# A change to a kernel

A Trainium2 kernel in Tile for eight cores. Each change is traced through the code before it is run; then its result is given, and at the end why.

## The inputs

From the reference program:

~~~python
kernel_name = 'mk_conv_preact_d1_conv_nchw384_9683d1'
_drawn_inputs = setup_float32
def setup_float32(seed: int = 0):
    np.random.seed(seed)
    _w = jnp.asarray
    def _rec_inputs():
        import jax
        import jax.numpy as jnp
        _gk = jax.random.key(0)
        x = -0.0002221 + 1 * jax.random.normal(jax.random.fold_in(_gk, 1), (16, 384, 64, 64), jnp.float32)
        return x
    x = _rec_inputs()
    def _L0_conv_setup():
        import jax, jax.numpy as jnp
        import numpy as np
        DIM = 384
        HEAD_DIM = 32
        NUM_HEADS = DIM // HEAD_DIM
        DOWN = 2
        EPS = 1e-12
        def conv1x1(x, w, b):
            y = jnp.einsum('oc,bchw->bohw', w, x)
            if b is not None:
                y = y + b[None, :, None, None]
            return y
        key = jax.random.key(0)
        ks = jax.random.split(key, 7)
        s = 1.0 / np.sqrt(DIM)
        x = jax.random.normal(ks[0], (16, DIM, 64, 64), dtype=jnp.float32)
        qk_w = jax.random.normal(ks[1], (2 * DIM, DIM), dtype=jnp.float32) * s
        qk_b = jax.random.normal(ks[2], (2 * DIM,), dtype=jnp.float32) * 0.02
        v_w = jax.random.normal(ks[3], (DIM, DIM), dtype=jnp.float32) * s
        v_b = jax.random.normal(ks[4], (DIM,), dtype=jnp.float32) * 0.02
        proj_w = jax.random.normal(ks[5], (DIM, DIM), dtype=jnp.float32) * s
        proj_b = jax.random.normal(ks[6], (DIM,), dtype=jnp.float32) * 0.02
        temperature = jnp.ones((NUM_HEADS, 1, 1), dtype=jnp.float32)
        return {'x': x, 'qk_w': qk_w, 'qk_b': qk_b, 'v_w': v_w, 'v_b': v_b, 'proj_w': proj_w, 'proj_b': proj_b, 'temperature': temperature}
    _L0_conv_all = _L0_conv_setup()
    _L0_conv_in = {k: v for k, v in _L0_conv_all.items() if k in ('qk_w', 'qk_b', 'v_w', 'v_b', 'proj_w', 'proj_b', 'temperature', )}
    del _L0_conv_all
    return {
        "x": x,
        "L0_conv_qk_w": _L0_conv_in["qk_w"],
        "L0_conv_qk_b": _L0_conv_in["qk_b"],
        "L0_conv_v_w": _L0_conv_in["v_w"],
        "L0_conv_v_b": _L0_conv_in["v_b"],
        "L0_conv_proj_w": _L0_conv_in["proj_w"],
        "L0_conv_proj_b": _L0_conv_in["proj_b"],
        "L0_conv_temperature": _L0_conv_in["temperature"],
    }
def setup_float32(seed=0):
    import zlib
    import numpy as np
    out = dict(_drawn_inputs(seed))
    spreads = {'L0_conv_temperature': (1.0, 0.6)}
    factors = {'L0_conv_qk_w': 36.521, 'L0_conv_qk_b': 64.0, 'L0_conv_v_b': 22.959}
    for name, (base, spread) in spreads.items():
        noise = np.random.default_rng([zlib.crc32(name.encode()), seed]).standard_normal(out[name].shape)
        drawn = base * np.exp(spread * noise) if base else spread * noise
        out[name] = jnp.asarray(drawn.astype(out[name].dtype))
    for name, factor in factors.items():
        out[name] = (out[name] * factor).astype(out[name].dtype)
    return out
def setup_inputs():
    return {k: jnp.asarray(v).astype(jnp.bfloat16) for k, v in setup_float32(0).items()}
~~~

## The kernel

This version passes the check below. Parts that the changes do not touch are left out, as marked.

~~~python
from concourse import bass, mybir
from concourse.libnrt import ArmIdentity, PhysicalAddress
from concourse.replica_groups import get_dma_mask_from_physical
BF = mybir.dt.bfloat16
F32 = mybir.dt.float32
ALU = mybir.AluOpType
AF = mybir.ActivationFunctionType
AX = mybir.AxisListType
ET = mybir.EngineType
C = 384
KC = 3
UPX = 1024
NU = 4
NB = 2
NPIX = 4096
NDS = 1024
FLOOR = (1e-12 / 32.0) ** 2
def input_shard_spec():
    return {"x": (("core_a", "core_b", "hbm"), None, None, None)}
def _arm_table():
    table = {}
    for k in range(512):
        arm = ArmIdentity(k, n=512)
        table[(arm.node_id_4, arm.logical)] = arm.pa
    return table
def kernel(tc, ins, outs):
# ... lines 27 to 42 left out
    ):
        recv = [
            [rp.tile([128, 2, KC, 512], BF, name=f"recv_{s}_{j}") for j in range(2)]
            for s in range(1, 8)
        ]
        def ps(name, tag, shape=(128, 512), dt=F32):
            return psp.tile(list(shape), dt, name=name, tag=tag, bufs=1)
# ... lines 50 to 53 left out
        ) as cc:
# ... lines 55 to 57 left out
            first_tile = pp.tile([128, 2, KC, 256], BF, name="x_first")
            for b in range(NB):
# ... lines 60 to 62 left out
                for j, n in enumerate(cuts):
# ... lines 64 to 66 left out
                    else:
                        t = pp.tile([128, n // h, KC, h], BF, name=f"x_{b}_{j}")[:]
# ... lines 69 to 71 left out
            def halves(b):
                out_ = []
                for t, px, n in pieces[b]:
                    h = min(n, 512)
                    out_ += [(t[:, j], px + j * h, h) for j in range(n // h)]
                return out_
            wqk = pp.tile([128, 6, C], BF, name="wqk")
            wv = pp.tile([128, KC, C], BF, name="wv")
            pw = pp.tile([128, KC, C], BF, name="pw")
            bcol = pp.tile([128, 2 * KC], BF, name="bcol")
            vbc = pp.tile([128, KC], BF, name="vbc")
            pbc = pp.tile([128, KC], BF, name="pbc")
            tcol = pp.tile([128, KC], BF, name="tcol")
            def load_x(b):
                for ap, px, n in sorted(halves(b), key=lambda h: (h[2] == 256, h[1])):
                    nc.sync.dma_start(out=ap, in_=xv[b][:, :, px : px + n])
# ... lines 88 to 101 left out
            ident = pp.tile([128, 128], BF, name="ident")
            indt = pp.tile([128, KC, 32], F32, name="indt")
            indTt = pp.tile([128, C], BF, name="indTt")
            gst = [pp.tile([128, 2, 2], BF, name=f"gs{b}") for b in range(NB)]
            first_y = pp.tile([128, 2, KC, 256], BF, name="y_first")
            ones = pp.tile([128, 512], BF, name="ones")
            negs = pp.tile([128, 128], BF, name="negs")
            xT = pp.tile([128, 2 * NU, 400], BF, name="xT")
            adiag = pp.tile([128, KC, 128], BF, name="adiag")
            wqkT = [pp.tile([128, KC, C], BF, name=f"ws{q}") for q in range(2)]
            T01 = [pp.tile([128, KC, 2, 9], F32, name=f"T{b}") for b in range(NB)]
            tkd = pp.tile([128, KC, 128], BF, name="tkd")
            tk2 = pp.tile([128, KC, 128], BF, name="tk2")
            tqr = pp.tile([128, 128], BF, name="tqr")
            tcm = pp.tile([128, KC + 1, KC], BF, name="tcm")
            tq2 = pp.tile([128, 128], BF, name="tq2")
            pTs = pp.tile([128, KC, C], BF, name="pTs")
            mask = pp.tile([128, 4, 32], F32, name="mask")
            indb = pp.tile([128, 32], BF, name="indb")
            onesf = pp.tile([128, 1], F32, name="onesf")
# ... lines 122 to 139 left out
            tcs = pp.tile([128, KC], F32, name="tcs")
            def make_indicators():
                nc.gpsimd.memset(indt[:], 1.0 / (12 * NPIX))
                nc.gpsimd.affine_select(
                    out=indt[:], in_=indt[:], compare_op=ALU.is_ge, fill=0.0,
                    base=0, pattern=[[128, KC], [-12, 32]], channel_multiplier=1,
                )
                nc.gpsimd.affine_select(
                    out=indt[:], in_=indt[:], compare_op=ALU.is_ge, fill=0.0,
                    base=11, pattern=[[-128, KC], [12, 32]], channel_multiplier=-1,
                )
                nc.gpsimd.tensor_scalar(indb[:], indt[:, 2, :], 12.0 * NPIX, None, ALU.mult)
            pbf = pp.tile([128, KC], F32, name="pbf")
            def make_indicators_t():
                nc.gpsimd.memset(indTt[:], 1.0)
                nc.gpsimd.affine_select(
                    out=indTt[:], in_=indTt[:], compare_op=ALU.is_ge, fill=0.0,
                    base=0, pattern=[[1, C]], channel_multiplier=-12,
                )
                nc.gpsimd.affine_select(
                    out=indTt[:], in_=indTt[:], compare_op=ALU.is_ge, fill=0.0,
                    base=11, pattern=[[-1, C]], channel_multiplier=12,
                )
            def warm(n, tag, cols=512):
                t = ps("warm", tag)
                for _ in range(n):
                    nc.tensor.matmul(
                        t[:, 0:cols], lhsT=ones[:, 0:128], rhs=ones[:, 0:cols], start=True, stop=True
                    )
            def copy(eng, out_, in_):
                if eng is nc.scalar:
                    nc.scalar.copy(out_, in_)
                else:
                    eng.tensor_copy(out_, in_)
            def batch(b):
                first = b == 0
                sml = nc.gpsimd if first else nc.vector
                V = nc.vector
                T = T01[b]
# ... lines 179 to 182 left out
                G = [ps(f"G{k}", f"A{k}") for k in range(KC)]
                srow = ps("srow", "C0")
                rows = [
                    wp.tile([128, KC, 256], BF, name=f"rows{i}", tag="rows", bufs=3)
# ... lines 187 to 192 left out
                def square(i, k, piece=None):
# ... lines 194 to 196 left out
                    junk = wp.tile([128, 512], BF, name=tag, tag=tag, bufs=2 if on_pool else 1)
                    for j, (ap, off, n) in enumerate(spans[proc[i]]):
# ... lines 199 to 205 left out
                        elif on_act:
                            nc.scalar.activation(dst, src, AF.Square, accum_out=acc)
                        else:
                            V.scalar_tensor_tensor(
                                out=dst, in0=src, scalar=1.0, in1=src,
                                op0=ALU.mult, op1=ALU.mult, accum_out=acc,
                            )
                def square_sum(i):
                    for j in range(2 if i == last else 4):
                        nc.tensor.matmul(
                            sqp[:, 0:32], lhsT=sqs[i][:, j * 128 : j * 128 + 128], rhs=indb[:],
                            start=(i == 0 and j == 0), stop=(i == last and j == 1), skip_group_check=True,
                        )
                def row_add(i):
                    for j, (ap, off, n) in enumerate(spans[proc[i]]):
                        rv = ap.rearrange("p k (r a w) -> p k r a w", a=2, w=64)
                        for k in range(KC):
# ... lines 223 to 225 left out
                            if i < last:
                                V.tensor_tensor(dst, rv[:, k, :, 0], rv[:, k, :, 1], ALU.add)
                            else:
                                V.scalar_tensor_tensor(
                                    out=dst, in0=rv[:, k, :, 0], scalar=1.0, in1=rv[:, k, :, 1],
                                    op0=ALU.mult, op1=ALU.add, accum_out=T[:, k, 0, 1 + j : 2 + j],
                                )
                def transp(i):
                    tp = tps[i] = ps(f"tp{i}", f"B{i % 2}")
                    for k in range(KC):
                        v = rows[i][:, k, :].rearrange("p (w e) -> p e w", e=2)
                        for j in range(2):
                            nc.tensor.matmul(
                                tp[:, k * 128 : (k + 1) * 128], lhsT=v[:, j], rhs=ident[:],
                                start=(j == 0), stop=(j == 1),
                            )
                def gram(i):
                    st, sp = i == 0, i >= 2 * NU - 2
                    skip = i == 2 * NU - 1
                    for k in range(KC):
                        nc.tensor.matmul(
                            G[k][:, k * 128 : C], lhsT=xT[:, i, k * 128 : (k + 1) * 128],
                            rhs=xT[:, i, k * 128 : C], start=st, stop=sp, skip_group_check=skip,
                        )
                        nc.tensor.matmul(
                            sqp[:, 32 + k : 33 + k], lhsT=xT[:, i, k * 128 : (k + 1) * 128],
                            rhs=xT[:, i, C : C + 1],
                            start=(st and k == 0 and not first), stop=(sp and k == KC - 1),
                            skip_group_check=True,
                        )
                    if not skip:
                        row_sums(i)
                def row_sums(i):
                    nc.tensor.matmul(
                        srow[:, 0:C], lhsT=negs[:], rhs=xT[:, i, 0:C], start=(i == 0), stop=(i == last)
                    )
                wT = [None] * KC
                def w_transpose(k, os=range(6)):
                    if wT[k] is None:
                        wT[k] = ps(f"wT{k}", ("B0", "B1", "D0")[k], (128, 2 * C), BF)
                    for o in os:
                        nc.tensor.transpose(
                            wT[k][:, o * 128 : (o + 1) * 128], wqk[:, o, k * 128 : (k + 1) * 128], ident[:]
                        )
                for i in range(2 * NU):
                    row_add(i)
                    transp(i)
                    if i == last:
                        for j in range(len(spans[proc[i]])):
                            for k in range(KC):
                                square(i, k, j)
                            if j == 0:
                                copy(nc.scalar, xT[:, i - 1, 0:C], tps[i - 1][:, 0:C])
                    else:
                        for k in range(KC):
                            square(i, k)
                        if i > 0:
                            copy(V, xT[:, i - 1, 0:C], tps[i - 1][:, 0:C])
                    if i > 0:
                        if first:
                            square_sum(i - 1)
                            if i == last:
                                square_sum(last)
                        gram(i - 1)
                if first:
                    make_indicators_t()
                    nc.gpsimd.tensor_scalar(tcs[:], tcol[:], float(2**30), None, ALU.mult)
                    nc.gpsimd.tensor_copy(pbf[:], pbc[:])
                copy(V, xT[:, last, 0:C], tps[last][:, 0:C])
                V.tensor_copy(T[:, :, 0, 0], sqp[:, 32:35])
                if first:
                    sqc = wp.tile([128, 32], F32, name="sqc", tag="sqc", bufs=1)
                    V.tensor_copy(sqc[:], sqp[:, 0:32])
                row_sums(last)
                gp = ps("gp", "D0")
                for k in range(KC):
                    nc.tensor.matmul(
# ... lines 303 to 305 left out
                    )
                if first:
                    nc.tensor.matmul(
                        gp[0:32, 17:18], lhsT=sqc[:], rhs=onesf[:], start=False, stop=True,
                        skip_group_check=True,
                    )
                gram(last)
                w_transpose(0)
                w_transpose(1)
                srow_sb = wp.tile([128, C], F32, name="srow_sb", tag="srow_sb")
                nc.scalar.copy(srow_sb[:], srow[:, 0:C])
                gs = wp.tile([32, 4], F32, name="gs", tag="gs", bufs=2)
                V.tensor_reduce(gs[:, 0:2], gp[0:32, 0:18].rearrange("p (a b) -> p a b", a=2), AX.X, ALU.add)
# ... lines 319 to 324 left out
                sc = wp.tile([128, KC], F32, name="sc", tag="sc", bufs=2)
# ... lines 326 to 330 left out
                wraw = wp.tile([128, C], BF, name="wraw", tag="wraw", bufs=1)
                nc.scalar.copy(wraw[:], wT[0][:, C : 2 * C])
                Gc = wp.tile([128, KC, C], BF, name="Gc", tag="Gc", bufs=1)
                def centre(k):
                    V.scalar_tensor_tensor(
                        out=Gc[:, k, k * 128 : C], in0=srow_sb[:, k * 128 : C], scalar=sc[:, k : k + 1],
                        in1=G[k][:, k * 128 : C], op0=ALU.mult, op1=ALU.add,
                    )
                centre(0)
                bp = ps("bp", "D1")
                for k in range(KC):
                    nc.tensor.matmul(
                        bp[:, 4 * k : 4 * k + 4], lhsT=indTt[:, k * 128 : (k + 1) * 128],
                        rhs=gst[b][:].rearrange("p a b -> p (a b)"),
                        start=True, stop=True,
                    )
                w_transpose(2)
                low = ps("low", "C0", (128, 2 * C), BF)
                if first:
                    for e in range(KC):
                        nc.tensor.transpose(
                            low[:, C + e * 128 : C + (e + 1) * 128], wv[:, e, 256:384], ident[:]
                        )
                nc.tensor.transpose(low[:, 0:128], Gc[:, 0, 128:256], ident[:])
                nc.tensor.transpose(low[:, 128:256], Gc[:, 0, 256:384], ident[:])
                mr = wp.tile([128, KC, 2], F32, name="mr", tag="mr", bufs=2)
                V.tensor_reduce(
# ... lines 358 to 361 left out
                def w_scale(eng, part, k):
                    src = wraw[:] if (part, k) == (1, 0) else wT[k][:, part * C : (part + 1) * C]
                    if eng is nc.scalar:
                        nc.scalar.activation(ws[part][:, k, :], src, AF.Copy, scale=mr[:, k, 1:2])
                    else:
                        V.tensor_scalar(ws[part][:, k, :], src, mr[:, k, 1:2], None, ALU.mult)
                uf = wp.tile([128, KC], F32, name="uf", tag="uf", bufs=2)
                ub = wp.tile([128, KC], BF, name="ub", tag="ub", bufs=2)
                sml.tensor_scalar(uf[:], sc[:], 1.0 / NPIX, None, ALU.mult)
                nm = wp.tile([128, KC, 2], BF, name="nm", tag="nm", bufs=2)
                nf = wp.tile([128, KC], F32, name="nf", tag="nf", bufs=2)
                sml.tensor_scalar(nf[:], mr[:, :, 0], -1.0, None, ALU.mult)
                sml.tensor_copy(nm[:, :, 0], nf[:])
                sml.tensor_tensor(nm[:, :, 1], nf[:], nm[:, :, 0], ALU.subtract)
                H = [wp.tile([128, KC, C], BF, name=f"H{p}", tag=f"H{p}", bufs=1) for p in range(2)]
                E = [wp.tile([128, KC, C], BF, name=f"E{p}", tag=f"E{p}", bufs=1) for p in range(2)]
                hp = [None, None]
                def h_one(part, k, c):
                    nc.tensor.matmul(
                        hp[part][c][:, 0:C], lhsT=Gc[:, k, c * 128 : (c + 1) * 128],
                        rhs=ws[part][:, k, :], start=(k == 0), stop=(k == KC - 1),
                    )
                def h0_col(c):
                    for k in range(c + 1):
                        nc.tensor.matmul(
                            hp[0][c][:, 0:C], lhsT=Gh[:, c, :] if k == c else Gc[:, k, c * 128 : (c + 1) * 128],
                            rhs=ws[0][:, k, :], start=(k == 0), stop=(k == c),
                        )
                def h_evac(part, c, eng):
                    if eng is nc.scalar:
                        nc.scalar.activation(H[part][:, c, :], hp[part][c][:, 0:C], AF.Copy, scale=(2 - part) / 16384)
                    else:
                        V.tensor_scalar(H[part][:, c, :], hp[part][c][:, 0:C], 1.0 / 16384, None, ALU.mult)
                def e_mul(part, c):
                    V.tensor_tensor(E[part][:, c, :], H[part][:, c, :], ws[part][:, c, :], ALU.mult)
# ... lines 397 to 399 left out
                w_scale(nc.scalar, 1, 1)
                nc.scalar.copy(Gc[:, 1, 0:128], low[:, 0:128])
                w_scale(nc.scalar, 1, 2)
                hp[1] = [ps(f"H1{c}", ("A0", "D1", "A1")[c]) for c in range(KC)]
                def h_row(part, k, cs=range(KC)):
                    for c in cs:
                        h_one(part, k, c)
                h_row(1, 0)
                nc.tensor.transpose(low[:, 256:384], Gc[:, 1, 256:384], ident[:])
                nc.scalar.copy(Gc[:, 2, 0:256], low[:, 128:384])
                V.tensor_tensor(ub[:], uf[:], mr[:, :, 0], ALU.subtract)
                w_scale(V, 0, 1)
                w_scale(V, 0, 2)
                w_scale(V, 0, 0)
                if first:
                    wvs = wp.tile([128, KC, C], BF, name="wvs", tag="wvs", bufs=1)
                    def v_scale(eng, c, src):
                        if eng is nc.scalar:
                            nc.scalar.activation(wvs[:, c, :], src, AF.Copy, scale=mr[:, c, 1:2])
                        else:
                            V.tensor_scalar(wvs[:, c, :], src, mr[:, c, 1:2], None, ALU.mult)
                    v_scale(nc.scalar, 2, low[:, C : 2 * C])
                h_row(1, 1)
                h_row(1, 2)
                tp = ps("tcol", "C0")
                for j in (3, 4, 5, 0, 1, 2):
                    part, d = divmod(j, KC)
                    for k in range(KC):
# ... lines 428 to 430 left out
                        )
                tcf = tcm[:].rearrange("p a b -> p (a b)")
                V.tensor_tensor(tcf[:, 0 : KC * (KC + 1) : KC + 1][:, 0:KC], tp[:, KC : 2 * KC], bcol[:, KC : 2 * KC], ALU.add)
                V.tensor_tensor(tcm[:, KC, :], tp[:, 0:KC], bcol[:, 0:KC], ALU.add)
                for c in range(KC):
                    h_evac(1, c, nc.scalar)
                    e_mul(1, c)
                hp[0] = [ps(f"H0{c}", ("B0", "B1", "D0")[c]) for c in range(KC)]
                Gh = wp.tile([128, KC, 128], BF, name="Gh", tag="Gh", bufs=1)
                for k in range(KC):
                    sml.tensor_scalar(Gh[:, k, :], Gc[:, k, k * 128 : (k + 1) * 128], 0.5, None, ALU.mult)
                h0_col(0)
                h0_col(1)
                trk, trq = ps("trk", "A0"), ps("trq", "A2")
                for d in range(KC):
                    nc.tensor.matmul(
                        trk[0:KC, d * 128 : (d + 1) * 128], lhsT=tcm[:, d, :], rhs=ident[:], start=True, stop=True
                    )
                nc.tensor.matmul(trq[0:KC, 0:128], lhsT=tcm[:, KC, :], rhs=ident[:], start=True, stop=True)
                h0_col(2)
                h_evac(0, 0, nc.scalar)
                e_mul(0, 0)
                h_evac(0, 1, nc.scalar)
                e_mul(0, 1)
                nc.scalar.copy(tkd[0:KC].rearrange("p d c -> p (d c)"), trk[0:KC, 0:C])
                nc.scalar.copy(tqr[0:KC, :], trq[0:KC, 0:128])
                sml.tensor_tensor(tq2[0:KC, :], tqr[0:KC, :], tqr[0:KC, :], ALU.mult)
                nc.scalar.activation(tk2[0:KC].rearrange("p d c -> p (d c)"), trk[0:KC, 0:C], AF.Square)
                V.scalar_tensor_tensor(
                    out=E[0][:, 2, :], in0=hp[0][2][:, 0:C], scalar=2.0 / 16384, in1=ws[0][:, 2, :],
                    op0=ALU.mult, op1=ALU.mult,
                )
                if first:
                    vfirst = wp.tile([128, KC, 2, 256], BF, name="vfirst", tag="vfirst", bufs=1)
                    vp = [[None] * KC, [None] * KC]
                    def v_mm(q, e):
                        vp[q][e] = ps(f"v{q}{e}", (("A0", "A1", "A2"), ("B0", "B1", "D0"))[q][e])
                        for c in range(KC):
                            nc.tensor.matmul(
                                vp[q][e][:, 0:256], lhsT=wvs[:, c, e * 128 : (e + 1) * 128],
                                rhs=first_tile[:, q, c, :], start=(c == 0), stop=(c == KC - 1),
                            )
                nn = ps("nn", "C0")
                t2k = tk2[:].rearrange("p d (g e) -> p d g e", g=4)
                for k in range(KC):
                    ev = E[1][:, k, :].rearrange("p (d g e) -> p d g e", d=KC, g=4)
                    for g in range(4):
                        nc.tensor.matmul(
                            nn[32 * g : 32 * g + 32, 0:96], lhsT=ones[:, 0:32], rhs=ev[:, :, g],
                            start=(k == 0), stop=False, skip_group_check=True,
                        )
                S = ps("S", "D1")
                for g in range(4):
                    gsl = slice(32 * g, 32 * g + 32)
                    for d in range(KC):
                        hs = slice(d * 128 + 32 * g, d * 128 + 32 * g + 32)
                        for k in range(KC):
                            nc.tensor.matmul(
                                S[gsl, 32 * d : 32 * d + 32], lhsT=ws[0][:, k, hs],
                                rhs=H[1][:, k, hs], start=(k == 0), stop=False,
                            )
                        nc.tensor.matmul(
                            S[gsl, 32 * d : 32 * d + 32], lhsT=tqr[:, gsl],
                            rhs=tkd[:, d, gsl], start=False, stop=True,
                        )
                for g in range(4):
                    nc.tensor.matmul(
                        nn[32 * g : 32 * g + 32, 0:96], lhsT=ones[:, 0:32], rhs=t2k[:, :, g],
                        start=False, stop=True, skip_group_check=True,
                    )
                if first:
                    wvp = ps("wvT", "A1", (128, 2 * C), BF)
                    for c in range(2):
                        for e in range(KC):
                            lo = c * C + e * 128
                            nc.tensor.transpose(
                                wvp[:, lo : lo + 128], wv[:, e, c * 128 : (c + 1) * 128], ident[:]
                            )
                    v_scale(nc.scalar, 0, wvp[:, 0:C])
                    v_scale(V, 1, wvp[:, C : 2 * C])
                nq = ps("nq", "B0")
                for d in range(KC):
                    for k in range(KC):
                        nc.tensor.matmul(
                            nq[:, d : d + 1], lhsT=E[0][:, k, d * 128 : (d + 1) * 128],
                            rhs=ones[:, 0:1], start=(k == 0), stop=False,
                        )
                    nc.tensor.matmul(
                        nq[:, d : d + 1], lhsT=tq2[:],
                        rhs=ident[:, d : d + 1], start=False, stop=True,
                    )
                if first:
                    pT0 = ps("pT0", "D0", (128, C), BF)
                    pT12 = ps("pT12", "B1", (128, 2 * C), BF)
                    for k in (1, 2, 0):
                        dst = pT12 if k else pT0
                        for o in range(KC):
                            lo = (k // 2) * C + o * 128
                            nc.tensor.transpose(
                                dst[:, lo : lo + 128], pw[:, o, k * 128 : (k + 1) * 128], ident[:]
                            )
                    bvp = ps("bvp", "C0")
                    for e in range(KC):
                        for c in range(KC):
                            nc.tensor.matmul(
                                bvp[:, 2 * e : 2 * e + 2], lhsT=wvs[:, c, e * 128 : (e + 1) * 128],
                                rhs=nm[:, c, :], start=(c == 0), stop=(c == KC - 1),
                            )
                    for q, e in ((0, 0), (0, 1), (0, 2), (1, 0), (1, 1), (1, 2)):
                        v_mm(q, e)
                nrm = wp.tile([128, 99], F32, name="nrm", tag="nrm", bufs=1)
                if first:
                    bv = wp.tile([128, KC], F32, name="bv", tag="bv", bufs=1)
                    def v_bias(j):
                        V.tensor_tensor(
                            bv[:], vbc[:] if j == 0 else bv[:],
                            bvp[:, 0:6].rearrange("p (e j) -> p e j", j=2)[:, :, j], ALU.add,
                        )
                    def v_evac(q, e):
                        nc.scalar.activation(
                            vfirst[:, e, q, :], vp[q][e][:, 0:256], AF.Identity, bias=bv[:, e : e + 1]
                        )
                def bc(t):
                    return t[:].unsqueeze(2).broadcast_to([128, KC, 32])
                L = wp.tile([128, KC, 32], F32, name="L", tag="L", bufs=1)
                def norm_ln(part, lo, hi):
                    V.tensor_scalar(nrm[:, lo:hi], part[:, 0 : hi - lo], FLOOR, None, ALU.max)
                    nc.scalar.activation(nrm[:, lo:hi], nrm[:, lo:hi], AF.Ln, scale=float(2**30))
                norm_ln(nn, 0, 96)
                V.tensor_tensor(L[:], S[:, 0:96].rearrange("p (d e) -> p d e", d=KC), bc(tcs), ALU.mult)
                norm_ln(nq, 96, 99)
                for lo, hi in ((0, 96), (96, 99)):
                    nc.scalar.activation(nrm[:, lo:hi], nrm[:, lo:hi], AF.Exp, scale=-0.5)
                V.tensor_tensor(L[:], L[:], nrm[:, 0:96].rearrange("p (d e) -> p d e", d=KC), ALU.mult)
                V.tensor_tensor(L[:], L[:], nrm[:, 96:99].unsqueeze(2).broadcast_to([128, KC, 32]), ALU.mult)
                mx = wp.tile([128, KC], F32, name="mx", tag="mx", bufs=1)
                if first:
                    v_bias(0)
                V.tensor_reduce(mx[:], L[:], AX.X, ALU.max)
                if first:
                    v_bias(1)
                V.tensor_tensor(L[:], L[:], bc(mx), ALU.subtract)
                if first:
                    V.tensor_copy(pTs[:, 0, :], pT0[:])
                    for k in (1, 2):
                        nc.scalar.copy(pTs[:, k, :], pT12[:, (k - 1) * C : k * C])
                nc.scalar.activation(L[:], L[:], AF.Exp)
                if first:
                    for e in range(KC):
                        v_evac(0, e)
                    v_evac(1, 0)
                sm = wp.tile([128, KC], F32, name="sm", tag="sm", bufs=1)
                V.tensor_reduce(sm[:], L[:], AX.X, ALU.add)
                V.reciprocal(sm[:], sm[:])
                for d in range(KC):
                    V.scalar_tensor_tensor(
                        out=adiag[:, d, :].rearrange("p (g e) -> p g e", g=4),
                        in0=L[:, d : d + 1, :].broadcast_to([128, 4, 32]), scalar=sm[:, d : d + 1],
                        in1=mask[:], op0=ALU.mult, op1=ALU.mult,
                    )
                PA = wp.tile([128, KC, C], BF, name="PA", tag="PA", bufs=1)
                pap = [ps(f"PA{e}", ("C0", "D1", "A0")[e]) for e in range(KC)]
                for e in range(KC):
                    nc.tensor.matmul(pap[e][:, 0:C], lhsT=adiag[:, e, :], rhs=pTs[:, e, :], start=True, stop=True)
                copy(nc.scalar, PA[:, 0, :], pap[0][:, 0:C])
                copy(V, PA[:, 1, :], pap[1][:, 0:C])
                copy(nc.scalar, PA[:, 2, :], pap[2][:, 0:C])
                if first:
                    v_evac(1, 1)
                    v_evac(1, 2)
                if first:
                    for q in range(2):
                        pt = [ps(f"y{q}{o}", (("A1", "A2", "B0"), ("C0", "D1", "B1"))[q][o]) for o in range(KC)]
                        def y_mm(o, e):
                            nc.tensor.matmul(
                                pt[o][:, 0:256], lhsT=PA[:, e, o * 128 : (o + 1) * 128],
                                rhs=vfirst[:, e, q, :], start=(e == 0 and o != 1), stop=(e == KC - 1),
                            )
                        nc.tensor.matmul(
                            pt[1][:, 0:256], lhsT=ident[:], rhs=first_tile[:, q, 1, :], start=True, stop=False,
                        )
                        eo = [(e, o) for e in range(KC) for o in range(KC)]
                        for e, o in eo if q == 0 else sorted(eo, key=lambda t: t[1]):
                            y_mm(o, e)
                        for o in range(KC):
                            if o == 1:
                                nc.scalar.activation(
                                    first_y[:, q, o, :], pt[o][:, 0:256], AF.Identity, bias=pbf[:, o : o + 1]
                                )
                            else:
                                V.scalar_tensor_tensor(
                                    out=first_y[:, q, o, :], in0=pt[o][:, 0:256], scalar=pbf[:, o : o + 1],
                                    in1=first_tile[:, q, o, :], op0=ALU.add, op1=ALU.add,
                                )
                weff = wp.tile([128, KC, C], BF, name="weff", tag="weff", bufs=1)
                wep = [ps(f"We{c}", ("A0", "A1", "A2")[c]) for c in range(KC)]
                for c in range(KC):
                    for e in range(KC):
                        nc.tensor.matmul(
                            wep[c][:, 0:C], lhsT=wv[:, e, c * 128 : (c + 1) * 128], rhs=PA[:, e, :],
                            start=(e == 0), stop=(e == KC - 1),
                        )
                def w_evac(eng, c, lo, hi):
                    if eng is nc.scalar:
                        nc.scalar.activation(weff[:, c, lo:hi], wep[c][:, lo:hi], AF.Copy, scale=mr[:, c, 1:2])
                    else:
                        V.tensor_scalar(weff[:, c, lo:hi], wep[c][:, lo:hi], mr[:, c, 1:2], None, ALU.mult)
                w_evac(V, 0, 0, C)
                w_evac(nc.scalar, 1, 0, C)
                w_evac(V, 2, 0, C)
                bps = ps("bps", "D0")
                for o in range(KC):
                    osl = slice(o * 128, (o + 1) * 128)
# ... lines 644 to 648 left out
                for o in range(KC):
                    for c in range(KC):
                        nc.tensor.matmul(
                            bps[:, 4 + 2 * o : 6 + 2 * o], lhsT=weff[:, c, o * 128 : (o + 1) * 128],
                            rhs=nm[:, c, :], start=(c == 0), stop=(c == KC - 1),
                        )
                bo = wp.tile([128, KC], F32, name="bo", tag="bo", bufs=2)
# ... lines 656 to 660 left out
                for j, (ap, px, n) in enumerate(hv):
                    if n == 256:
                        continue
                    tags = (("B0", "B1", "D0"), ("A0", "A1", "A2"))[j % 2]
                    pt = [ps(f"o{o}", tags[o]) for o in range(KC)]
                    for c in range(KC):
                        for o in range(KC):
                            nc.tensor.matmul(
                                pt[o][:, 0:n], lhsT=weff[:, c, o * 128 : (o + 1) * 128],
                                rhs=ap[:, c, :], start=(c == 0), stop=(c == KC - 1),
                            )
                    for o in range(KC):
                        V.scalar_tensor_tensor(
                            out=ap[:, o, :], in0=pt[o][:, 0:n], scalar=bo[:, o : o + 1],
                            in1=ap[:, o, :], op0=ALU.add, op1=ALU.add,
                        )
            with tc.manual_schedule(engines={ET.PE, ET.Activation, ET.DVE, ET.Pool}):
                warm(6, "D1")
                make_indicators()
                batch(0)
                batch(1)
            rounds = [
                (b, first_y[:, px // 256 : px // 256 + 1] if n == 256 else t, px, n)
                for b in range(NB) for t, px, n in pieces[b]
            ]
            nr = len(rounds)
            def parts(k, r):
                return KC if rounds[k][3] == 256 and r == 1 else 1
            with tc.manual_schedule(engines={ET.SP, ET.Pool}):
                for arm in tc.SwitchCoreId([ET.Pool, ET.SP]):
                    r = arm.logical % 8
                    base = arm.logical - r
                    if r == 0:
                        cc.wait_entry_barrier(synchronizes=[t[:] for q in recv for t in q])
                        def store(i, px, n, src, o=slice(0, KC)):
                            h = min(n, 512)
                            for j in range(n // h):
                                lo = px + j * h
                                nc.sync.dma_start(out=ov[i][:, o, lo : lo + h], in_=src[:, j, o])
                        def own(k, o=slice(0, KC)):
                            b, t, px, n = rounds[k]
                            store(b, px, n, t, o)
                        def landing(s, k):
                            n = rounds[k][3]
                            h = min(n, 512)
                            flat = recv[s - 1][k % 2][:].rearrange("p h k w -> p (h k w)")
                            return flat[:, 0 : KC * n].rearrange("p (h k w) -> p h k w", k=KC, w=h)
# ... lines 708 to 710 left out
                        def give_credit():
                            k, s = pending.pop(0)
                            peer = phys[(arm.node_id_4, base + s)]
                            mask = get_dma_mask_from_physical(arm.pa.phys, peer.phys)
                            cc.remote_sem_update(
                                credit[k % 2], pid=peer.pnc, routing_id=peer.rid,
                                dma_engine_mask=mask & -mask, release=[recv[s - 1][k % 2][:]],
                            )
# ... lines 719 to 733 left out
                        while pending:
                            give_credit()
                    else:
                        root = phys[(arm.node_id_4, base)]
                        mask = get_dma_mask_from_physical(arm.pa.phys, root.phys)
                        for k, (b, t, px, n) in enumerate(rounds):
                            if k >= 2:
                                cc.wait_inc(credit[k % 2], 1, acquire=[], block_collective=True)
                            dst = recv[r - 1][k % 2][:].rearrange("p h k w -> p (h k w)")
                            src = t.rearrange("p h k w -> p (h k w)")
                            step = KC * n // parts(k, r)
                            for lo in range(0, KC * n, step):
                                cc.remote_dma(
                                    dst[:, lo : lo + step], src[:, lo : lo + step],
                                    remote_sem=arrive[r - 1][k % 2],
                                    pid=root.pnc, routing_id=root.rid, dma_engine_mask=mask,
                                )
~~~

## The check

Each version is built for the chip and then run in the instruction-level simulator with its race detector on. The run must end, and the outputs must be finite and agree with the reference within bounds. A version can fail by a data race, a semaphore race, a deadlock, NaN or inf, wrong values, a read of memory that it has not written, or a refusal by the build. The simulator fills memory that was never written with NaN and refuses most reads of bytes that still belong to an earlier tile. Tile gives a tile its slot at its first write; tiles of one tag take their slots in the order in which the code first writes them, while other ready work may be reordered; a deadlock over slots is found when the kernel is built. The race detector takes semaphore waits and drains, with what follows from them, as order. Queue order serves between TensorE's matmuls and transposes, except in the row-tile case below; on another engine it does not order a compute instruction's write after an earlier compute instruction's read, whatever the distance. It also counts as data races, when nothing orders them, two engines on one PSUM bank and 32-partition quadrant, reads included; two matmuls from different row tiles of one tiling mode into one bank and quadrant; and two Pool instructions in which different Q7 cores both read or both write the same 16 partitions, the cores being counted from each operand's start partition. A wait on an engine's compute instruction covers its earlier compute instructions. Most reads of SBUF or PSUM bytes last written under another tensor's name are refused, padding included.

## Change 1, to the kernel above

~~~diff
--- before.py
+++ after.py
@@ -441,34 +441,43 @@
                     sml.tensor_scalar(Gh[:, k, :], Gc[:, k, k * 128 : (k + 1) * 128], 0.5, None, ALU.mult)
                 h0_col(0)
                 h0_col(1)
-                trk, trq = ps("trk", "A0"), ps("trq", "A2")
+                h0_col(2)
+                trk, trq = ps("trk", "A0"), ps("trq", "D1")
+                nc.tensor.matmul(trq[0:KC, 0:128], lhsT=tcm[:, KC, :], rhs=ident[:], start=True, stop=True)
                 for d in range(KC):
                     nc.tensor.matmul(
                         trk[0:KC, d * 128 : (d + 1) * 128], lhsT=tcm[:, d, :], rhs=ident[:], start=True, stop=True
                     )
-                nc.tensor.matmul(trq[0:KC, 0:128], lhsT=tcm[:, KC, :], rhs=ident[:], start=True, stop=True)
-                h0_col(2)
+                if first:
+                    wvp = [ps(f"wvT{c}", ("A1", "A2")[c], (128, C), BF) for c in range(2)]
+                    for c in (1, 0):
+                        for e in range(KC):
+                            nc.tensor.transpose(
+                                wvp[c][:, e * 128 : (e + 1) * 128], wv[:, e, c * 128 : (c + 1) * 128], ident[:]
+                            )
                 h_evac(0, 0, nc.scalar)
                 e_mul(0, 0)
                 h_evac(0, 1, nc.scalar)
                 e_mul(0, 1)
-                nc.scalar.copy(tkd[0:KC].rearrange("p d c -> p (d c)"), trk[0:KC, 0:C])
                 nc.scalar.copy(tqr[0:KC, :], trq[0:KC, 0:128])
                 sml.tensor_tensor(tq2[0:KC, :], tqr[0:KC, :], tqr[0:KC, :], ALU.mult)
                 nc.scalar.activation(tk2[0:KC].rearrange("p d c -> p (d c)"), trk[0:KC, 0:C], AF.Square)
+                nc.scalar.copy(tkd[0:KC].rearrange("p d c -> p (d c)"), trk[0:KC, 0:C])
                 V.scalar_tensor_tensor(
                     out=E[0][:, 2, :], in0=hp[0][2][:, 0:C], scalar=2.0 / 16384, in1=ws[0][:, 2, :],
                     op0=ALU.mult, op1=ALU.mult,
                 )
                 if first:
+                    v_scale(V, 1, wvp[1][:])
+                if first:
                     vfirst = wp.tile([128, KC, 2, 256], BF, name="vfirst", tag="vfirst", bufs=1)
                     vp = [[None] * KC, [None] * KC]
                     def v_mm(q, e):
                         vp[q][e] = ps(f"v{q}{e}", (("A0", "A1", "A2"), ("B0", "B1", "D0"))[q][e])
-                        for c in range(KC):
+                        for c in (2, 1, 0):
                             nc.tensor.matmul(
                                 vp[q][e][:, 0:256], lhsT=wvs[:, c, e * 128 : (e + 1) * 128],
-                                rhs=first_tile[:, q, c, :], start=(c == 0), stop=(c == KC - 1),
+                                rhs=first_tile[:, q, c, :], start=(c == 2), stop=(c == 0),
                             )
                 nn = ps("nn", "C0")
                 t2k = tk2[:].rearrange("p d (g e) -> p d g e", g=4)
@@ -479,6 +488,22 @@
                             nn[32 * g : 32 * g + 32, 0:96], lhsT=ones[:, 0:32], rhs=ev[:, :, g],
                             start=(k == 0), stop=False, skip_group_check=True,
                         )
+                for g in range(4):
+                    nc.tensor.matmul(
+                        nn[32 * g : 32 * g + 32, 0:96], lhsT=ones[:, 0:32], rhs=t2k[:, :, g],
+                        start=False, stop=True, skip_group_check=True,
+                    )
+                nq = ps("nq", "B0")
+                for d in range(KC):
+                    for k in range(KC):
+                        nc.tensor.matmul(
+                            nq[:, d : d + 1], lhsT=E[0][:, k, d * 128 : (d + 1) * 128],
+                            rhs=ones[:, 0:1], start=(k == 0), stop=False,
+                        )
+                    nc.tensor.matmul(
+                        nq[:, d : d + 1], lhsT=tq2[:],
+                        rhs=ident[:, d : d + 1], start=False, stop=True,
+                    )
                 S = ps("S", "D1")
                 for g in range(4):
                     gsl = slice(32 * g, 32 * g + 32)
@@ -493,32 +518,6 @@
                             S[gsl, 32 * d : 32 * d + 32], lhsT=tqr[:, gsl],
                             rhs=tkd[:, d, gsl], start=False, stop=True,
                         )
-                for g in range(4):
-                    nc.tensor.matmul(
-                        nn[32 * g : 32 * g + 32, 0:96], lhsT=ones[:, 0:32], rhs=t2k[:, :, g],
-                        start=False, stop=True, skip_group_check=True,
-                    )
-                if first:
-                    wvp = ps("wvT", "A1", (128, 2 * C), BF)
-                    for c in range(2):
-                        for e in range(KC):
-                            lo = c * C + e * 128
-                            nc.tensor.transpose(
-                                wvp[:, lo : lo + 128], wv[:, e, c * 128 : (c + 1) * 128], ident[:]
-                            )
-                    v_scale(nc.scalar, 0, wvp[:, 0:C])
-                    v_scale(V, 1, wvp[:, C : 2 * C])
-                nq = ps("nq", "B0")
-                for d in range(KC):
-                    for k in range(KC):
-                        nc.tensor.matmul(
-                            nq[:, d : d + 1], lhsT=E[0][:, k, d * 128 : (d + 1) * 128],
-                            rhs=ones[:, 0:1], start=(k == 0), stop=False,
-                        )
-                    nc.tensor.matmul(
-                        nq[:, d : d + 1], lhsT=tq2[:],
-                        rhs=ident[:, d : d + 1], start=False, stop=True,
-                    )
                 if first:
                     pT0 = ps("pT0", "D0", (128, C), BF)
                     pT12 = ps("pT12", "B1", (128, 2 * C), BF)
@@ -536,7 +535,7 @@
                                 bvp[:, 2 * e : 2 * e + 2], lhsT=wvs[:, c, e * 128 : (e + 1) * 128],
                                 rhs=nm[:, c, :], start=(c == 0), stop=(c == KC - 1),
                             )
-                    for q, e in ((0, 0), (0, 1), (0, 2), (1, 0), (1, 1), (1, 2)):
+                    for q, e in ((0, 0), (0, 1), (0, 2), (1, 0)):
                         v_mm(q, e)
                 nrm = wp.tile([128, 99], F32, name="nrm", tag="nrm", bufs=1)
                 if first:
@@ -557,10 +556,12 @@
                     V.tensor_scalar(nrm[:, lo:hi], part[:, 0 : hi - lo], FLOOR, None, ALU.max)
                     nc.scalar.activation(nrm[:, lo:hi], nrm[:, lo:hi], AF.Ln, scale=float(2**30))
                 norm_ln(nn, 0, 96)
+                norm_ln(nq, 96, 99)
                 V.tensor_tensor(L[:], S[:, 0:96].rearrange("p (d e) -> p d e", d=KC), bc(tcs), ALU.mult)
-                norm_ln(nq, 96, 99)
                 for lo, hi in ((0, 96), (96, 99)):
                     nc.scalar.activation(nrm[:, lo:hi], nrm[:, lo:hi], AF.Exp, scale=-0.5)
+                if first:
+                    v_scale(nc.scalar, 0, wvp[0][:])
                 V.tensor_tensor(L[:], L[:], nrm[:, 0:96].rearrange("p (d e) -> p d e", d=KC), ALU.mult)
                 V.tensor_tensor(L[:], L[:], nrm[:, 96:99].unsqueeze(2).broadcast_to([128, KC, 32]), ALU.mult)
                 mx = wp.tile([128, KC], F32, name="mx", tag="mx", bufs=1)
@@ -578,7 +579,6 @@
                 if first:
                     for e in range(KC):
                         v_evac(0, e)
-                    v_evac(1, 0)
                 sm = wp.tile([128, KC], F32, name="sm", tag="sm", bufs=1)
                 V.tensor_reduce(sm[:], L[:], AX.X, ALU.add)
                 V.reciprocal(sm[:], sm[:])
@@ -596,11 +596,12 @@
                 copy(V, PA[:, 1, :], pap[1][:, 0:C])
                 copy(nc.scalar, PA[:, 2, :], pap[2][:, 0:C])
                 if first:
+                    v_mm(1, 1)
+                    v_evac(1, 0)
                     v_evac(1, 1)
-                    v_evac(1, 2)
                 if first:
                     for q in range(2):
-                        pt = [ps(f"y{q}{o}", (("A1", "A2", "B0"), ("C0", "D1", "B1"))[q][o]) for o in range(KC)]
+                        pt = [ps(f"y{q}{o}", (("A1", "A2", "C0"), ("D1", "B0", "A0"))[q][o]) for o in range(KC)]
                         def y_mm(o, e):
                             nc.tensor.matmul(
                                 pt[o][:, 0:256], lhsT=PA[:, e, o * 128 : (o + 1) * 128],
@@ -609,8 +610,11 @@
                         nc.tensor.matmul(
                             pt[1][:, 0:256], lhsT=ident[:], rhs=first_tile[:, q, 1, :], start=True, stop=False,
                         )
+                        if q == 1:
+                            v_mm(1, 2)
+                            v_evac(1, 2)
                         eo = [(e, o) for e in range(KC) for o in range(KC)]
-                        for e, o in eo if q == 0 else sorted(eo, key=lambda t: t[1]):
+                        for e, o in eo:
                             y_mm(o, e)
                         for o in range(KC):
                             if o == 1:
@@ -623,7 +627,7 @@
                                     in1=first_tile[:, q, o, :], op0=ALU.add, op1=ALU.add,
                                 )
                 weff = wp.tile([128, KC, C], BF, name="weff", tag="weff", bufs=1)
-                wep = [ps(f"We{c}", ("A0", "A1", "A2")[c]) for c in range(KC)]
+                wep = [ps(f"We{c}", ("A1", "A2", "C0")[c]) for c in range(KC)]
                 for c in range(KC):
                     for e in range(KC):
                         nc.tensor.matmul(
~~~

### Trace

1. The diff, hunk by hunk.
 - Hunk 1: `h0_col(2)` moves before `trk`/`trq`, and `trq` goes from tag A2 to D1. `wvp` becomes two BF tiles, `wvT0` (A1) and `wvT1` (A2), transposed here for c = 1, then 0. The `tkd` copy moves after `tk2`. `v_scale(V, 1, wvp[1][:])` comes early. `v_mm` runs c in (2, 1, 0).
 - Hunk 2: the closing `nn` matmuls and all of `nq` (B0) move before `S` (D1).
 - Hunk 3: the old `nn`, `wvT` and `nq` blocks go, and with them `v_scale(nc.scalar, 0, wvp[:, 0:C])`, which stood before the `bvp` block.
 - Hunk 4: only v00, v01, v02 and v10 are issued at the old place.
 - Hunk 5: `norm_ln(nq)` moves before the L multiply. `v_scale(nc.scalar, 0, wvp[0][:])` now stands after the Exp over `nrm`.
 - Hunks 6 to 8: `v_evac(1, 0)` moves later, `v_mm(1, 1)` follows the PA copies, and `v_mm(1, 2)` goes into q == 1. The y tags become A1, A2, C0 and D1, B0, A0.
 - Hunk 9: We tags become A1, A2, C0.

2. Column 2 of H0. `h0_col(2)` needs `Gh[:, 2, :]`, `Gc[:, 2, 0:128]`, `Gc[:, 2, 128:256]` and `ws[0]`. `Gh` is written by the loop just above. The low part of `Gc` comes from `nc.scalar.copy(Gc[:, 2, 0:256], low[:, 128:384])`, and ws[0] from the three `w_scale(V, 0, ...)` calls. All stand earlier in the code, so this closes.

3. Does `trq` on D1 find a free slot? Around this point D1 holds bp, H11, trq, S in turn. H11 is read by `h_evac(1, 1, nc.scalar)` before this point. S is first written after `nc.scalar.copy(tqr[0:KC, :], trq[0:KC, 0:128])`, whose only input is trq. Nothing there waits for S, so D1 closes up to S.

4. The new transposes. `wvT0` and `wvT1` are [128, 384] BF, 768 bytes per partition, inside one 2048-byte bank. Their output dtype matches the BF input, and each has an even 128-column run on a 4-byte start. A1's previous tile H12 was evacuated by `h_evac(1, 2, nc.scalar)`. A2's previous tile G2 has its centring call in lines left out, so its last reader is not printed; nothing rests on it here.

5. `nn` and `nq`. The `nn` start per quadrant is at k = 0, then k = 1, 2, then t2k with stop. `tk2` is written by the Square activation before them. `nq` reads E[0] columns 0, 1 (`e_mul`) and 2 (the V instruction), and `tq2` from `sml`. B0's previous tile H00 was read by `h_evac(0, 0, nc.scalar)`. The `tkd` copy still precedes S. These close.

6. Who writes `wvs`? Three slices are needed. Slice 2: `v_scale(nc.scalar, 2, low[:, C : 2 * C])`, early. Slice 1: `v_scale(V, 1, wvp[1][:])`, before `nn`. Slice 0: only `v_scale(nc.scalar, 0, wvp[0][:])`, now after the Exp loop on `nrm`.
 The readers of slice 0 are `bvp`, with c = 0 first in its range(KC), and each `v_mm`, with c = 0 last. The `bvp` loops and the calls v_mm(0,0), (0,1), (0,2), (1,0) all stand before `nrm = wp.tile(...)`, hence before that write.
 Can the reversed c order save it? No: for (0, 0) it reads slices 2, 1, 0, and the third read is still traced before the write. No dependency makes the matmul wait for the write. The tracked edge is the reverse one, write after read: v_scale 0 must wait for those matmuls.

7. Consequence for slot A1. Tag A1 has bufs=1, and its order is H12, wvT0, v01. `v_mm(0, 1)` calls `ps("v01", "A1")`, and its first matmul (c = 2) writes it. That matmul needs wvT0 released. The release needs every accessor of wvT0: the three transposes and `v_scale(nc.scalar, 0, wvp[0][:])`.
 That v_scale writes `wvs[:, 0, :]`, which v_mm(0, 1) reads in its c = 0 matmul, `lhsT=wvs[:, 0, 128:256]`. So v_scale waits for that matmul, which comes after the c = 2 matmul of the same group on TensorE.
 The chain is: v01's first write -> release of wvT0 -> v_scale 0 -> v01's c = 0 read -> v01's first write. It is a closed cycle.

8. Could another order break the cycle? PE and Activation are under `tc.manual_schedule`. Even without that, the c = 0 matmul (start=False, accumulating in v01) must follow the c = 2 matmul (start=True) on the same PSUM bytes. v_scale 0 is a write after that read whatever else moves. The cycle holds on any schedule, in batch(0), where `first` is true.
 A2 has no such trouble: wvT1's only reader is v_scale 1, which precedes v02.

9. If the slots did not lock, `bvp`'s c = 0 matmul would read `wvs[:, 0, :]` from bytes never written under that name. That is a second fault, met only in the simulator.

10. The remaining places. B1: pT12 is copied to pTs by Activation before v_mm(1, 1). D0: pT0 is copied by V before v_mm(1, 2). y02 (C0), y10 (D1) and y12 (A0) follow the copies of pap[0], pap[1] and pap[2]. y11 (B0) follows v_evac(1, 0). v_evac(1, 2) precedes the y_mm of q = 1, which read `vfirst[:, 2, 1, :]`. We0, We1 and We2 follow the reads of y00, y01 and y02. Each y group has its own bank, so the e-major order clears no other group's bits. These close.

11. Weighing. The slot cycle on A1 between v01 and wvT0 is certain and is met at build time. The unwritten read of `wvs[:, 0, :]` would be met only in the simulator, so it ranks second. The forecast is a deadlock over the slot of tag A1, found when the kernel is built.

Verdict before the run: it deadlocks (chance of passing: 2 in 100).

### Result

The version deadlocked.

~~~text
concourse.bass_interp.DeadlockException: Deadlock detected!
Tile v01_740 (needed by I-741, InstMatmult from kernel.py::478) is waiting for a slot of tag 'A1' of pool 'ps' (bufs=1); all of that tag's slots are held by wvT0_617.
If the tiles on a line above must be live at the same time, raise bufs= for their tag or give some of them another tag.
Core 0, ins I-742, InstMatmult from kernel.py::478 deadlocked waiting for instruction I-741, InstMatmult from kernel.py::478 to start in instruction I-742
Core 0, ins I-743, InstMatmult from kernel.py::478 deadlocked waiting for instruction I-742, InstMatmult from kernel.py::478 to start in instruction I-743
Core 0, ins I-762, InstActivation from kernel.py::418 deadlocked waiting for instruction I-743, InstMatmult from kernel.py::478 to complete in instruction I-762
Core 0, ins I-762, InstActivation from kernel.py::418 deadlocked waiting for instruction I-747, InstMatmult from kernels/t
~~~

## Trying a fix

Steps 6 and 7 of the trace found this: v01_740 waits at I-741 for tag A1, held by wvT0_617, while the activation I-762 waits for matmul I-743. The cut message agrees. The repair must write slice 0 of `wvs` before `bvp` and every `v_mm`; beside slice 1, `wvT0` is already transposed.

~~~diff
--- before.py
+++ after.py
@@ -470,4 +470,5 @@
                 if first:
                     v_scale(V, 1, wvp[1][:])
+                    v_scale(nc.scalar, 0, wvp[0][:])
                 if first:
                     vfirst = wp.tile([128, KC, 2, 256], BF, name="vfirst", tag="vfirst", bufs=1)
@@ -561,6 +562,4 @@
                 for lo, hi in ((0, 96), (96, 99)):
                     nc.scalar.activation(nrm[:, lo:hi], nrm[:, lo:hi], AF.Exp, scale=-0.5)
-                if first:
-                    v_scale(nc.scalar, 0, wvp[0][:])
                 V.tensor_tensor(L[:], L[:], nrm[:, 0:96].rearrange("p (d e) -> p d e", d=KC), ALU.mult)
                 V.tensor_tensor(L[:], L[:], nrm[:, 96:99].unsqueeze(2).broadcast_to([128, KC, 32]), ALU.mult)
~~~

Slice 0 now depends only on its three transposes and `mr`, so `wvT0` can be released before `v01` is written, and `bvp` and all `v_mm` calls read written bytes. No tile or byte is added. The deadlock may have hidden a fault in the new tag orders; the printed users of B0, B1, C0, D0 and D1 form no other cycle. The lines left out are a small remaining risk. Chance of passing: 90 in 100.

The patched version passed the check.

The run confirms that the slot cycle is gone and that the reads of slice 0 follow its write; the patched version was not run on a chip. The patch cures the fault. It gives up the late place of the slice 0 scaling, behind the Exp loop on Activation. Moving `bvp` and the four `v_mm` calls directly behind that scaling should also break the cycle.

## Why change 1 failed

The rule that decides the case is that Tile tracks dependencies in code order: a write that stands behind its reader waits for that reader and cannot supply it. A tag with one slot then locks when the waiting write also reads the tile that holds the slot, and the reader it waits for can run only once a new tile has that slot. Before the change, both `v_scale` calls on the single `wvT` stood ahead of `bvp` and every `v_mm`. The build stopped while ordering instructions.

On a chip. The build stops while the instructions are being ordered, so no program exists and nothing reaches a chip.

The trace in hindsight. The forecast was right, by the true cause. Step 6 decided it, by finding the write of `wvs[:, 0, :]` behind its readers, and step 7 turned that into the slot cycle. The release of `wvT0` is the link that the message leaves to the code. The second fault of step 9, reads of slice 0 before its write, was not run in the failing version; the patched version does not have it, since the `v_scale` call now precedes `bvp` and the `v_mm` calls. The pass also supports the closures in step 10, as those lines are unchanged there. Step 4 left the last reader of G2 open on left-out lines, and nothing depended on it. Step 2 named the wrong operands: besides `Gh[:, 2, :]` and `ws[0]`, `h0_col(2)` reads `Gc[:, 0, 256:384]` and `Gc[:, 1, 256:384]`, not the low part of `Gc[:, 2, :]`. Both are already read by earlier transposes into `low`, so the step's conclusion holds.

To carry over. When a write that fills one slice of a shared tile is moved later, list every reader of that slice and check that each still follows it in code order. Then check whether a reader's output tile needs the single slot that the moved instruction's source still holds.
